# A change to a kernel

A Trainium2 kernel in raw Bass. Each change is traced through the code before it is run; then its result is given, and at the end why.

## The inputs

From the reference program:

~~~python
kernel_name = 'mk_decoder_preln_d1_seqx_r4_f9e012'
~~~

The reference program's inputs, by name, type and shape:

~~~text
x: float32 [1, 2048, 256]
ctx_1024: float32 [1, 1601, 256]
mask_BxSxS2_bf1: bool [1, 2048, 1601]
L0_attn_Wq: float32 [256, 256]
L0_attn_bq: float32 [256]
L0_attn_Wv: float32 [256, 256]
L0_attn_bv: float32 [256]
L0_attn_anomaly_matrix: float32 [256, 256]
L0_xattn_Wq: float32 [256, 256]
L0_xattn_Wkv: float32 [256, 512]
L0_xattn_Wo: float32 [256, 256]
L0_ffn_W1: float32 [4, 256, 1024]
L0_ffn_b1: float32 [4, 1024]
L0_ffn_W2: float32 [4, 1024, 256]
L0_ffn_b2: float32 [4, 256]
L0_ffn_Wg: float32 [256, 4]
L0_ffn_bg: float32 [4]
~~~

## The kernel

This version passes the check below. Parts that the changes do not touch are left out, as marked.

~~~python
from contextlib import ExitStack
import numpy as np
import concourse.bass as bass
from concourse import mybir
ALU = mybir.AluOpType
ACT = mybir.ActivationFunctionType
AX = mybir.AxisListType
F32 = mybir.dt.float32
F32R = mybir.dt.float32r
F16 = mybir.dt.float16
BF16 = mybir.dt.bfloat16
U8 = mybir.dt.uint8
I32 = mybir.dt.int32
U32 = mybir.dt.uint32
P = 128
N = 2048
D = 256
C = D // P
T = N // P
M = 1601
H = 4
HD = D // H
KB = 402
MP = 4 * KB
MC = -(-M // P)
MLAST = M - (MC - 1) * P
NB = N // 512
E = 4
DF = 1024
FC = DF // P
EPS = 1e-5
PAD_BIAS = -3.38e38
MAX_CAP = 3.0e38
MASKED = 3.4e38
REGION = N + P
SPARE = E * REGION
REC = D + 4
BLOCKS = T + E - 1
XROWS = SPARE + E * P
V_TOP = 4096.0
SELF_TOP = 16384.0
P_TOP = 16384.0
XHALF = 2 * 512
RING = 4
NOBODY = 65536.0
WE = 2 * C * DF
NG = -(-MC // 4)
XG = [range(4 * g, min(4 * g + 4, MC)) for g in range(NG)]
BANKS = {("x", 2, 2): 0, ("x", 2, 3): 1, ("xn",): 2, ("x", 3, 0): 0, ("xq",): 2, ("qs",): 2,
# ... lines 50 to 53 left out
def stage_of(use):
    if use[0] in ("s", "sum"):
        return 0
    if use[0] in ("xn", "xq", "qs") or (use[0] == "x" and (use[1] < 2 or use[1:] in ((2, 0), (2, 1)))):
        return 1
    return 2
def build(nc, io):
    with ExitStack() as ctx:
        emit(nc, io, ctx)
def emit(nc, io, ctx):
    def sb(name, shape, dt, on=None):
        return (on or ctx).enter_context(nc.sbuf_tensor(name, shape, dt))
    def sem(name):
        return ctx.enter_context(nc.semaphore(name))
    u_dram = nc.dram_tensor("u_dram", [T, P, 2 * C, P], F32, kind="Internal").ap()
    rows_dram = nc.dram_tensor("rows_dram", [XROWS, REC], F32, kind="Internal").ap()
    w1_dram = nc.dram_tensor("w1_dram", [2, T, P, 512], F32, kind="Internal").ap()
    w2_dram = nc.dram_tensor("w2_dram", [2, T, P, 512], F32, kind="Internal").ap()
    scores = ctx.enter_context(nc.psum_tensor("scores", [P, 4, 512], F32))
    flip = ctx.enter_context(nc.psum_tensor("flip", [P, 3, 512], F32))
    self_out = flip[:, 2, :]
    cross_out = ctx.enter_context(nc.psum_tensor("cross_out", [P, 512], F32))
# ... lines 76 to 119 left out
    vals_self = sb("vals_self", [P, T, 2, D], F16, keep)
    exp_self = sb("exp_self", [P, N], F32, keep)
    ps_self = sb("ps_self", [P, 4, 2, 512], F16, keep)
    constants_set = sem("constants_set")
    x_rows_loaded = [sem(f"x_rows_loaded{g}") for g in range(4)]
    biases_loaded = sem("biases_loaded")
    pro = ExitStack()
    w_raw = sb("w_raw", [P, 3, C, D], F32, pro)
    w_self = sb("w_self", [P, 3, 2, C, D], F32R, pro)
    x_all = sb("x_all", [P, T, D], F32, pro)
    mixed = sb("mixed", [P, 2, 2, C, D], F32R, pro)
    mixed_bias = sb("mixed_bias", [P, 2, C], F32, pro)
    u_out = sb("u_out", [P, 4, 2 * C, P], F32R, pro)
    v_tmp = sb("v_tmp", [P, 2, D], F32, pro)
    v_bound = sb("v_bound", [P, 6], F32, pro)
    bound16 = sb("bound16", [P, 1], BF16, pro)
    stats_pro = sb("stats_pro", [P, T, 6], F32, pro)
    mv_pro = sb("mv_pro", [P, T, 2], F32, pro)
    var_eps = sb("var_eps", [P, T], F32, pro)
    rstd_pro = sb("rstd_pro", [P, T], F32, pro)
    std_pro = sb("std_pro", [P, T], F32, pro)
    norm_eps = sb("norm_eps", [P, T], F32, pro)
    norm_inv = sb("norm_inv", [P, T], F32, pro)
    row_scale = sb("row_scale", [P, T], F32, pro)
    bq_col = sb("bq_col", [P, C], F32, pro)
    bv_row = sb("bv_row", [P, D], F32, pro)
    pro.close()
    keys_cross = sb("keys_cross", [P, 2, H, MP], F32R, keep)
    vals_cross = sb("vals_cross", [P, MC, H, 2, HD], F16, keep)
    pro2 = ExitStack()
    w2_raw = sb("w2_raw", [P, 4, C, D], F32, pro2)
    wk_dup = sb("wk_dup", [P, 2, C, H, 2, HD], F32R, pro2)
    wv_cross = sb("wv_cross", [P, 2, C, D], F32R, pro2)
    ctx_raw = sb("ctx_raw", [P, C, KB], F32, pro2)
    ctx_t = sb("ctx_t", [P, 2, C, MP], F32R, pro2)
    v_f32 = sb("v_f32", [P, MC, D], F32, pro2)
    v_max = sb("v_max", [P, 2, 4], F32, pro2)
    v_top = sb("v_top", [P, 2], F32, pro2)
    pro2.close()
    loop = ExitStack()
    u_tile = sb("u_tile", [P, 2 * C, P], F32R, loop)
    x_tile = sb("x_tile", [P, D], F32, loop)
    w_piece = sb("w_piece", [P, 2, 512], F32R, loop)
    w_high = sb("w_high", [P, 2, 512], F32R, loop)
    mask_tile = sb("mask_tile", [P, M], U8, loop)
    mask_bias = sb("mask_bias", [P, MP], BF16, loop)
# ... lines 166 to 211 left out
    pro_flipped = sem("pro_flipped")
    pro_xt_hi = sem("pro_xt_hi")
    pro_xt_lo = sem("pro_xt_lo")
    wq_flipped = sem("wq_flipped")
    mixed_ready = sem("mixed_ready")
    mixed_hi = sem("mixed_hi")
    mixed_lo = sem("mixed_lo")
    bias_mixed = sem("bias_mixed")
    mixed_bias_set = sem("mixed_bias_set")
    pro_u_ready = sem("pro_u_ready")
    u_hi_ready = sem("u_hi_ready")
    u_lo_ready = sem("u_lo_ready")
    u_stored = sem("u_stored")
    pro_v_ready = sem("pro_v_ready")
    pro_v_biased = sem("pro_v_biased")
    pro_v_hi = sem("pro_v_hi")
    bound_step = sem("bound_step")
    bound_summed = sem("bound_summed")
    bound_rooted = sem("bound_rooted")
    self_scale_step = sem("self_scale_step")
    pro_v_lo = sem("pro_v_lo")
    prologue_done = sem("prologue_done")
    cross_w_loaded = sem("cross_w_loaded")
    cross_w_hi = sem("cross_w_hi")
    cross_w_lo = sem("cross_w_lo")
    ctx_loaded = sem("ctx_loaded")
    ctx_hi = sem("ctx_hi")
    ctx_lo = sem("ctx_lo")
    cross_k_ready = sem("cross_k_ready")
    cross_k_hi = sem("cross_k_hi")
    cross_k_lo = sem("cross_k_lo")
    cross_v_ready = sem("cross_v_ready")
    cross_v_copied = sem("cross_v_copied")
    v_max_part = sem("v_max_part")
    v_top_ready = sem("v_top_ready")
    norm_step = sem("norm_step")
    v_pool_step = sem("v_pool_step")
    v_scale_step = sem("v_scale_step")
# ... lines 250 to 349 left out
    def bank(use):
        return BANKS[use]
    GROUPS = N // 512
    def value_chunks(n):
        return range(MC * n // (2 * H), MC * (n + 1) // (2 * H))
    block = ctx.enter_context(nc.Block())
    CONSTANTS = 15
    MIDDLE = 5
    def run_pipeline(eng, body, tiles=1):
        for j in (0, 1, 2):
            body(j, j)
        with eng.Fori(3, T - tiles, tiles) as j:
            for n in range(tiles):
                body(j + n, MIDDLE)
        for j in (T - 1, T, T + 1):
            body(j, j)
    def run_blocks(eng, body):
        for b in range(RING + 1):
            body(b, b)
        with eng.Fori(RING + 1, BLOCKS - 1 - RING, RING) as b:
            for n in range(RING):
                body(b + n, RING + 1 + n)
        for b in (BLOCKS - 2, BLOCKS - 1, BLOCKS):
            body(b, b)
    @block.sync
    def _(sp):
# ... lines 376 to 381 left out
        sp.dma_start(bq_col[:, :], io["bq"].rearrange("(c p) -> p c", p=P), allow_slow_non_contiguous=True).then_inc(biases_loaded, 16)
        sp.dma_start(bv_row[:, :], bass.AP(io["bv"].tensor, 0, [[0, P], [1, D]])).then_inc(biases_loaded, 16)
        sp.dma_start(bg_row[:, :], bass.AP(io["bg"].tensor, 0, [[0, P], [1, E]])).then_inc(biases_loaded, 16)
        sp.dma_start(wg[:, :, :], io["Wg"].rearrange("(c p) e -> p c e", p=P)).then_inc(biases_loaded, 16)
        wkv = io["Wkv"].rearrange("(c p) n -> p c n", p=P)
        sp.dma_start(w2_raw[:, 0, :, :], wkv[:, :, 0:D]).then_inc(cross_w_loaded, 16)
        sp.dma_start(w2_raw[:, 1, :, :], wkv[:, :, D:2 * D]).then_inc(cross_w_loaded, 16)
        sp.dma_start(w2_raw[:, 2, :, :], io["xWq"].rearrange("(c p) n -> p c n", p=P)).then_inc(cross_w_loaded, 16)
        sp.dma_start(w2_raw[:, 3, :, :], io["Wo"].rearrange("(c p) n -> p c n", p=P)).then_inc(cross_w_loaded, 16)
        def store_u(g):
            sp.wait_ge(u_lo_ready, C * (g + 1))
            sp.wait_ge(u_hi_ready, C * (g + 1))
            sp.dma_start(u_dram[4 * g:4 * g + 4].rearrange("t p c s -> p t c s"), u_out[:, :, :, :].bitcast(F32)).then_inc(u_stored, 16)
        ctx_v = io["ctxT"].rearrange("(c p) m -> p c m", p=P)
        for g in range(GROUPS):
            lo, hi = g * KB, min((g + 1) * KB, M)
            if g:
                sp.wait_ge(ctx_lo, g)
            sp.dma_start(ctx_raw[:, :, 0:hi - lo], ctx_v[:, :, lo:hi]).then_inc(ctx_loaded, 16)
            if g:
                store_u(g - 1)
        store_u(GROUPS - 1)
        sp.wait_ge(u_stored, 16 * GROUPS)
        sp.wait_ge(cross_w_lo, 4)
        def loads_a(t):
            sp.dma_start(u_tile[:, :, :].bitcast(F32), u_dram[bass.ds(t, 1), :, :, :].rearrange("a p c s -> p (a c) s")).then_inc(u_loaded, 16)
        def loads_x(t):
            sp.dma_start(x_tile[:, :], io["x"][bass.ds(t * P, P), :]).then_inc(x_loaded, 16)
        def loads_m(t):
            sp.dma_start(mask_tile[:, :], io["mask"][bass.ds(t * P, P), :]).then_inc(mask_loaded, 16)
        w1_pieces = io["W1"].rearrange("e (q r) (s f) -> (e q) (r s) f", q=4, s=2)
        w2_pieces = io["W2"].rearrange("e (q r p) d -> (e q) p r d", q=4, p=P)
        def load_piece(t):
            sp.dma_start(w_piece[:, 0, :].bitcast(F32), w1_pieces[bass.ds(t, 1), :, :].rearrange("a p f -> p (a f)")).then_inc(piece_loaded, 16)
            sp.dma_start(w_piece[:, 1, :].bitcast(F32).rearrange("p (r d) -> p r d", r=2),
                         w2_pieces[bass.ds(t, 1), :, :, :].rearrange("a p r d -> p (a r) d")).then_inc(piece_loaded, 16)
        def keep_piece(t):
            for part, held in ((0, w_high), (1, w_piece)):
                sp.dma_start(w1_dram[part, bass.ds(t, 1), :, :].rearrange("a p f -> p (a f)"), held[:, 0, :].bitcast(F32)).then_inc(piece_kept, 16)
                sp.dma_start(w2_dram[part, bass.ds(t, 1), :, :].rearrange("a p f -> p (a f)"), held[:, 1, :].bitcast(F32)).then_inc(piece_kept, 16)
        regions = rows_dram[0:SPARE, :].rearrange("(e b p) c -> b p e c", e=E, p=P)
        def first_pads():
            sp.dma_start(regions[0, :, :, :], pads[:, :].unsqueeze(1).broadcast_to([P, E, REC])).then_inc(pads_out, 16)
        def pad_block(t):
            sp.wait_ge(pads_out, 16 * t)
            sp.dma_start(regions[bass.ds(t, 1), :, :, :].rearrange("a p e c -> p (a e) c"),
                         pads[:, :].unsqueeze(1).broadcast_to([P, E, REC])).then_inc(pads_out, 16)
# ... lines 429 to 459 left out
        def load_w1(e):
            whole = w1s[:, e * WE:(e + 1) * WE].bitcast(F32).rearrange("p (two c f) -> p two c f", two=2, c=C)
            for part in range(2):
                sp.dma_start(whole[:, part, :, :], w1_parts[part, e, :, :, :].rearrange("c p f -> p c f")).then_inc(w1_loaded, 16)
        def load_w2(e):
            whole = w2s[:, e * WE:(e + 1) * WE].bitcast(F32).rearrange("p (two q f) -> p two q f", two=2, q=4)
            for part in range(2):
                sp.dma_start(whole[:, part, :, :], w2_parts[part, e, :, :, :].rearrange("q p f -> p q f")).then_inc(w2_loaded, 16)
# ... lines 468 to 484 left out
        def load_rows(b, k):
            if k >= 1:
                sp.wait_ge(rows_loaded, 16 * b)
            row = sp.value_load(table[0:1, 0, bass.ds(b, 1)], min_val=0, max_val=XROWS - P)
            sp.dma_start(rows[:, k % RING, :], rows_dram[bass.ds(row, P), :]).then_inc(rows_loaded, 16)
        for b in range(2):
            load_rows(b, b)
        def blocks(b, k):
            if k < BLOCKS - 2:
                if k >= 2:
                    sp.wait_ge(f_base, b - 1)
                    sp.wait_ge(f_who, b - 1)
                load_rows(b + 2, k + 2)
# ... lines 498 to 500 left out
    def _(pool):
# ... lines 502 to 529 left out
        for g in range(4):
            if g == 2:
                pool.wait_ge(bound_step, 3)
                pool.tensor_tensor(v_bound[:, 2:3], v_bound[:, 1:2], plus_half[:, 0:1], ALU.pow).then_inc(bound_rooted, 1)
            cols = slice(4 * g, 4 * g + 4)
            pool.wait_ge(pro_var_ready, g + 1)
            pool.tensor_tensor(rstd_pro[:, cols], var_eps[:, cols], minus_half[:, cols], ALU.pow).then_inc(pro_powers, 1)
            pool.tensor_tensor(std_pro[:, cols], mv_pro[:, cols, 1], plus_half[:, cols], ALU.pow).then_inc(pro_powers, 1)
        pool.wait_ge(v_max_part, 4)
        pool.partition_all_reduce(v_max[:, 1, :], v_max[:, 0, :], P, bass.bass_isa.ReduceOp.max).then_inc(v_pool_step, 1)
# ... lines 540 to 593 left out
            def norm(b, k):
                pool.wait_ge(f_eps, b + 1)
                pool.tensor_tensor(rs_f[:, 1:2], rs_f[:, 0:1], minus_half[:, 0:1], ALU.pow).then_inc(f_rstd, 1)
                if k >= RING:
                    pool.wait_ge(f_stored, 16 * (b - RING + 1))
                pool.wait_ge(rows_loaded, 16 * (b + 1))
                pool.tensor_copy(who[:, k % RING, :], rows[:, k % RING, D:D + 1]).wait_op(constants_set, CONSTANTS, "sem-ge").then_inc(f_who, 1)
# ... lines 601 to 616 left out
    def _(pe):
        def three(out, lhs, rhs, first=True, last=True):
            n = 0
            for c in range(C):
                for a, b in ((0, 0), (0, 1), (1, 0)):
                    mm = pe.matmul(out, lhs(a, c), rhs(b, c), start=(n == 0 and first), stop=(n == 3 * C - 1 and last))
                    n += 1
            return mm
        def self_u(g):
            for o in range(C):
                if g == 0:
                    pe.wait_ge(mixed_lo, 2)
                    pe.wait_ge(bound_step, 3)
                    pe.wait_ge(mixed_bias_set, 2)
                pe.wait_ge(pro_xt_lo, C * (g + 1))
                if g:
                    pe.wait_ge(u_lo_ready, C * (g - 1) + o + 1)
                out = self_out if o == 0 else cross_out
                three(out[:, :], lambda a, c: mixed[:, 1, a, c, o * P:(o + 1) * P],
                      lambda b, c: keys_self[:, b, c, g * 512:(g + 1) * 512]).then_inc(pro_u_ready, 1)
        pe.wait_ge(constants_set, CONSTANTS)
        def flip_x_pro(g):
            for c in range(C):
                if g:
                    pe.wait_ge(rows_scaled, 4 * (g + 1))
                    pe.wait_ge(pro_xt_lo, C * (g - 1) + c + 1)
                for n in range(4):
                    if g == 0:
                        pe.wait_ge(rows_scaled, n + 1)
                    tr = pe.transpose(flip[:, c, n * P:(n + 1) * P], x_all[:, 4 * g + n, c * P:(c + 1) * P], ident[:, :])
                tr.then_inc(pro_flipped, 1)
# ... lines 648 to 658 left out
        def self_v(g):
            for n in range(4):
                if g == 0:
                    pe.wait_ge(self_w_lo, 3)
                pe.wait_ge(pro_xt_lo, C * (g + 1))
                if g and n % 2 == 0:
                    pe.wait_ge(pro_v_biased, 4 * (g - 1) + n + 2)
                three(scores[:, 2 + n // 2, (n % 2) * D:(n % 2 + 1) * D],
                      lambda a, c: keys_self[:, a, c, (4 * g + n) * P:(4 * g + n + 1) * P],
                      lambda b, c: w_self[:, 1, b, c, :]).then_inc(pro_v_ready, 1)
# ... lines 669 to 685 left out
        for o in range(C):
            n = 0
            for c in range(C):
                for part in range(2):
                    mm = pe.matmul(cross_out[:, 16 + o:17 + o], w_self[:, 0, part, c, o * P:(o + 1) * P].bitcast(F32),
                                   mixed_bias[:, 0, c:c + 1], start=(n == 0), stop=(n == 3))
                    n += 1
        mm.then_inc(bias_mixed, 1)
# ... lines 694 to 699 left out
        for m in range(MC):
            rows = P if m < MC - 1 else MLAST
            if m == 0:
                pe.wait_ge(cross_w_lo, 2)
            pe.wait_ge(ctx_lo, (m * P + rows - 1) // KB + 1)
            if m >= 2:
                pe.wait_ge(cross_v_copied, m - 1)
            three(flip[0:rows, m % 2, 0:D], lambda a, c: ctx_t[:, a, c, m * P:m * P + rows],
                  lambda b, c: wv_cross[:, b, c, :]).then_inc(cross_v_ready, 1)
        for g in range(4):
            for h in range(H):
# ... lines 711 to 714 left out
                else:
                    pe.wait_ge(pro_v_biased, 4 * GROUPS)
                three(scores[:, h, 0:KB], lambda a, c: wk_dup[:, a, c, h, :, :],
                      lambda b, c: ctx_t[:, b, c, g * KB:(g + 1) * KB]).then_inc(cross_k_ready, 1)
        pe.wait_ge(cross_k_lo, 4 * H)
        def self_scores(j, k, n):
            if n == 0:
                pe.wait_ge(u_loaded, 16 * (j + 1))
            if k >= 2:
                pe.wait_ge(cross_max_half if n < 2 else cross_max_ready, 4 * (j - 1))
            elif k == 1:
                pe.wait_ge(self_exp, 1 + n // 2)
            three(scores[:, n, :], lambda a, c: u_tile[:, a * C + c, :],
                  lambda b, c: keys_self[:, b, c, n * 512:(n + 1) * 512]).then_inc(scores_ready, 1)
        def self_flip(j, k, g):
            use = ("s", g)
            if g % 2 == 0:
                pe.wait_ge(self_exp, 2 * j + g // 2 + 1)
            for n in range(4):
                m = 4 * g + n
                tr = pe.transpose(flip[:, bank(use), n * P:(n + 1) * P], exp_self[:, m * P:(m + 1) * P], ident[:, :])
            tr.then_inc(self_flipped, 1)
        def self_values(j, k, g):
            pe.wait_ge(self_p_lo, 4 * j + g + 1)
            for n in range(4):
                m = 4 * g + n
                for a, b in ((0, 0), (0, 1), (1, 0)):
                    mm = pe.matmul(self_out[:, 0:D], ps_self[:, g, a, n * P:(n + 1) * P], vals_self[:, m, b, :],
                                   start=(m == 0 and a == 0 and b == 0), stop=(m == T - 1 and a == 1))
            mm.then_inc(self_p_used, 1)
        def cross_scores(j, k, h, half):
            if h == 0 and half == 0:
                pe.wait_ge(qt_ready, j)
            if h == 0 and k < T:
                pe.wait_ge(self_exp, 2 * j + half + 1)
            if h > 0 or k >= T:
                pe.wait_ge(cross_max_ready if half else cross_max_half, 4 * (j - 1) + h)
            for n in (2 * half, 2 * half + 1):
                for part in range(2):
                    mm = pe.matmul(scores[:, n, 0:KB], qt[:, h, :], keys_cross[:, part, h, n * KB:(n + 1) * KB],
                                   start=(part == 0), stop=(part == 1))
            mm.then_inc(cross_scores_ready, 1)
        def cross_flip(j, k, h, g):
            use = ("x", h, g)
            t = j - stage_of(use)
            if g % 2 == 0:
                pe.wait_ge(cross_exp_ready, 8 * t + 2 * h + g // 2 + 1)
            for n, m in enumerate(XG[g]):
                rows = P if m < MC - 1 else MLAST
                tr = pe.transpose(flip[0:rows, bank(use), n * P:(n + 1) * P], exp_cross[:, h % 2, m * P:m * P + rows], ident[:, :])
            tr.then_inc(cross_flipped, 1)
        def cross_values(j, k, h, g):
            t = j - (2 if (h, g) in ((2, 0), (2, 1)) else stage_of(("x", h, g)))
            pe.wait_ge(cross_p_lo, 16 * t + 4 * h + g + 1)
            if h == 0 and g == 0 and k >= 2:
                pe.wait_ge(o_summed, t)
            for n, m in enumerate(XG[g]):
                rows = P if m < MC - 1 else MLAST
                pe.matmul(cross_out[:, h * P:(h + 1) * P], ps_cross[0:rows, g, 0, n * P:(n + 1) * P],
                          vals_cross[0:rows, m, h, :, :], start=(m == 0), stop=False, skip_group_check=True)
                mm = pe.matmul(cross_out[:, h * P:h * P + HD], ps_cross[0:rows, g, 1, n * P:(n + 1) * P],
                               vals_cross[0:rows, m, h, 0, :], start=False, stop=(m == MC - 1), skip_group_check=True)
            mm.then_inc(cross_p_used, 1)
        def small(use, j, k, ready, value, filled, work):
            pe.wait_ge(ready, value)
            work(flip[:, bank(use), :]).then_inc(filled, 1)
        def flip_row(src):
            def work(out):
                for c in range(C):
                    tr = pe.transpose(out[:, c * P:(c + 1) * P], src[:, c * P:(c + 1) * P], ident[:, :])
                return tr
            return work
        def flip_queries(out):
            for h in range(H):
                tr = pe.transpose(out[:, h * P:(h + 1) * P], qs[:, h, :, :].bitcast(F32), ident[:, :])
            return tr
        def gate(out):
            for c in range(C):
                mm = pe.matmul(out[:, 0:E], x3t[:, c, :], wg[:, c, :], start=(c == 0), stop=(c == C - 1))
            return mm
        def rank(out):
            pe.matmul(out[:, 0:E], below[:, :], onehot16[:, :], start=True, stop=True)
            return pe.matmul(out[:, E:2 * E], ones[:, :], onehot16[:, :], start=True, stop=True)
# ... lines 798 to 956 left out
        def warm(count):
            for n in range(count):
                pe.transpose(scores[:, 3, 0:P], ident[:, :], ident[:, :])
# ... lines 960 to 962 left out
        def flip_x(b, k):
            pe.wait_ge(f_xn, b + 1)
            for c in range(C):
                tr = pe.transpose(self_out[:, c * P:(c + 1) * P], xn_f[:, c * P:(c + 1) * P], ident[:, :])
            tr.then_inc(f_x_flipped, 1)
# ... lines 968 to 1002 left out
    @block.scalar
    def _(act):
        def copy(out, in_, **kw):
            return act.activation(out, in_, ACT.Copy, **kw)
        act.wait_ge(self_w_loaded, 16 * 3)
        copy(w_self[:, 2, 0, :, :], w_raw[:, 2, :, :]).then_inc(self_w_hi, 1)
        act.wait_ge(wq_flipped, 1)
        copy(w_self[:, 0, 0, :, :], scores[:, 0, :].rearrange("p (c n) -> p c n", c=C)).then_inc(self_w_hi, 1)
        copy(w_self[:, 1, 0, :, :], w_raw[:, 1, :, :]).then_inc(self_w_hi, 1)
        def u_hi(g):
            for o in range(C):
                act.wait_ge(pro_u_ready, C * g + o + 1)
                if g:
                    act.wait_ge(u_stored, 16 * g)
                out = self_out if o == 0 else cross_out
                act.wait_ge(mixed_bias_set, 2)
                act.activation(u_out[:, :, o, :], out[:, :].rearrange("p (t s) -> p t s", t=4), ACT.Identity,
                               bias=mixed_bias[:, 1, o:o + 1]).then_inc(u_hi_ready, 1)
        def xt_hi_pro(g):
            for c in range(C):
                act.wait_ge(pro_flipped, C * g + c + 1)
                copy(keys_self[:, 0, c, g * 512:(g + 1) * 512], flip[:, c, :]).then_inc(pro_xt_hi, 1)
        xt_hi_pro(0)
        act.wait_ge(mixed_ready, 1)
        copy(mixed[:, 0, 0, :, :], scores[:, 1, :].rearrange("p (c n) -> p c n", c=C)).then_inc(mixed_hi, 1)
        act.wait_ge(mixed_ready, 2)
        copy(mixed[:, 1, 0, :, :], scores[:, 0, :].rearrange("p (c n) -> p c n", c=C), scale=1.0 / 16.0).then_inc(mixed_hi, 1)
        for g in range(GROUPS):
            if g < GROUPS - 1:
                xt_hi_pro(g + 1)
            for n in range(4):
                act.wait_ge(pro_v_biased, 4 * g + n + 1)
                act.wait_ge(self_scale_step, 2)
                act.activation(vals_self[:, 4 * g + n, 0, :], v_tmp[:, n % 2, :], ACT.Copy,
                               scale=self_scale[:, 0:1]).then_inc(pro_v_hi, 1)
            u_hi(g)
            if g == 0:
                act.wait_ge(cross_w_loaded, 64)
                for dup in range(2):
                    copy(wk_dup[:, 0, :, :, dup, :], w2_raw[:, 0, :, :].rearrange("p c (h d) -> p c h d", h=H)).then_inc(cross_w_hi, 1)
                for n, w in ((1, wv_cross), (2, wq_cross), (3, wo_cross)):
                    copy(w[:, 0, :, :], w2_raw[:, n, :, :]).then_inc(cross_w_hi, 1)
            act.wait_ge(ctx_loaded, 16 * (g + 1))
            act.wait_ge(v_scale_step, 1)
            copy(ctx_t[:, 0, :, g * KB:min((g + 1) * KB, M)], ctx_raw[:, :, 0:min(KB, M - g * KB)]).then_inc(ctx_hi, 1)
        for m in range(MC):
            rows = P if m < MC - 1 else MLAST
            act.wait_ge(cross_v_ready, m + 1)
            act.wait_ge(v_pool_step, 1)
            copy(v_f32[0:rows, m, :], flip[0:rows, m % 2, 0:D]).then_inc(cross_v_copied, 1)
        act.wait_ge(u_stored, 16 * GROUPS)
        act.wait_ge(u_lo_ready, C * GROUPS)
        act.wait_ge(pro_v_lo, 4 * GROUPS)
        for g in range(4):
            for h in range(H):
                act.wait_ge(cross_k_ready, H * g + h + 1)
                copy(keys_cross[:, 0, h, g * KB:(g + 1) * KB], scores[:, h, 0:KB]).then_inc(cross_k_hi, 1)
                if g >= 2:
                    for m in value_chunks(H * (g - 2) + h):
                        act.wait_ge(v_scale_step, 4)
                        act.activation(vals_cross[:, m, :, 0, :], v_f32[:, m, :].rearrange("p (h d) -> p h d", h=H), ACT.Copy,
                                       scale=v_scale[:, 0:1]).then_inc(cross_v_hi, 1)
        copy(barrier[:, 0:1], ident[:, 0:1]).then_inc(prologue_done, 1)
        act.wait_ge(prologue_done, 3)
        def piece_high(j):
            act.wait_ge(piece_loaded, 32 * (j + 1))
            copy(w_high[:, :, :], w_piece[:, :, :].bitcast(F32)).then_inc(piece_hi, 1)
        def cross_hi(j, k, h, g):
            use = ("x", h, g)
            t = j - stage_of(use)
            act.wait_ge(cross_flipped, 16 * t + 4 * h + g + 1)
            if h + g + k > 3 + 0:
                pass
            w = len(XG[g]) * P
            rows = P if g < NG - 1 else MLAST
            if not (k == 1 and h == 0):
                act.wait_ge(cross_p_used, 16 * t + 4 * h + g - 3)
            copy(ps_cross[0:rows, g, 0, 0:w], flip[0:rows, bank(use), 0:w]).then_inc(cross_p_hi, 1)
        def self_hi(j, k, g):
            act.wait_ge(self_flipped, 4 * j + g + 1)
            if k >= 1:
                act.wait_ge(self_p_used, 4 * j + g - 3)
            copy(ps_self[:, g, 0, :], flip[:, bank(("s", g)), :], scale=P_TOP).then_inc(self_p_hi, 1)
        def body(j, k):
            a, b, c = k < T, 1 <= k <= T, k >= 2
            if c:
                cross_hi(j, k, 2, 2)
            if b:
                act.wait_ge(xn_flipped, j)
                copy(xt[:, 0, :, :], flip[:, bank(("xn",)), 0:D].rearrange("p (c s) -> p c s", c=C)).then_inc(xt_hi, 1)
            if c:
                cross_hi(j, k, 2, 3)
            if a:
                piece_high(j)
            if b:
                act.wait_ge(q_ready, j)
                if k >= 2:
                    act.wait_ge(q_flipped, j - 1)
                copy(qs[:, :, 0, :], flip[:, bank(("xq",)), 0:D].rearrange("p (h d) -> p h d", h=H)).then_inc(qs_hi, 1)
            if c:
                cross_hi(j, k, 3, 0)
# ... lines 1104 to 1128 left out
            if c:
                act.wait_ge(o_flipped, j - 1)
                copy(ot[:, 0, :, :], flip[:, bank(("o",)), 0:D].rearrange("p (c s) -> p c s", c=C)).then_inc(ot_hi, 1)
            if b:
                cross_hi(j, k, 0, 0)
# ... lines 1134 to 1142 left out
            if c:
                act.wait_ge(x3_flipped, j - 1)
                if k > 2:
                    act.wait_ge(gate_ready, j - 2)
                copy(x3t[:, :, :], flip[:, bank(("x3",)), 0:D].rearrange("p (c s) -> p c s", c=C)).then_inc(x3t_ready, 1)
            if b:
                cross_hi(j, k, 1, 2)
# ... lines 1150 to 1157 left out
        def self_exps(j, k, half):
            if half == 0:
                act.wait_ge(self_max, j + 1)
                if k >= 1:
                    act.wait_ge(self_p_used, 4 * j)
                    act.wait_ge(x1_ready, j)
            banks = slice(half * NB // 2, (half + 1) * NB // 2)
            act.activation(exp_self[:, half * N // 2:(half + 1) * N // 2].rearrange("p (n s) -> p n s", n=NB // 2),
                           scores[:, banks, :], ACT.Exp, bias=sneg[:, 0:1],
                           accum_out=sden[:, half:half + 1]).then_inc(self_exp, 1)
        def cross_exp(j, k, h, half):
            if half == 0:
                act.wait_ge(cross_max_ready, 4 * (j - 1) + h + 1)
                if h == 0 and k >= 2:
                    act.wait_ge(o_step, 3 * (j - 1))
            cols = slice(XHALF, MP) if half else slice(0, XHALF)
            act.activation(exp_cross[:, h % 2, cols], exp_cross[:, h % 2, cols], ACT.Exp, bias=xneg[:, h % 2, 1:2],
                           scale=-1.0, accum_out=xden[:, half, h:h + 1]).then_inc(cross_exp_ready, 1)
        run_pipeline(act, body, 2)
        copy(barrier[:, 0:1], ident[:, 0:1]).then_inc(attention_done, 1)
        act.wait_ge(attention_done, 3)
        def blocks(b, k):
            def x_hi_f(b):
                act.wait_ge(f_x_flipped, b + 1)
                copy(xt_f[:, 0, :, :], self_out[:, 0:D].rearrange("p (c s) -> p c s", c=C)).then_inc(f_xt_hi, 1)
            def gelu(b, n):
                act.wait_ge(f_bias, 2 * b + n + 1)
                cols = slice(n * 512, (n + 1) * 512)
                act.activation(hidden[:, cols], hidden[:, cols], ACT.Gelu).then_inc(f_gelu, 1)
            if k == 0:
                x_hi_f(0)
            if k >= 1:
                for n in range(2):
                    act.wait_ge(f_h_flipped, 2 * (b - 1) + n + 1)
                    if k >= 2:
                        act.wait_ge(f_y, b - 1)
                    copy(ht[:, 0, 4 * n:4 * n + 4, :], flip[:, n, :].rearrange("p (c s) -> p c s", c=4)).then_inc(f_ht_hi, 1)
            if k < BLOCKS:
                gelu(b, 0)
# ... lines 1197 to 1202 left out
    def _(dve):
        def low(out, full, hi):
            return dve.tensor_tensor(out, full, hi, ALU.subtract)
        def statistics_pro(g):
            tiles = range(4 * g, 4 * g + 4)
            dve.wait_ge(x_rows_loaded[g], 16)
            for t in tiles:
                dve.bn_stats(stats_pro[:, t, :], x_all[:, t, :]).then_inc(pro_stats, 1)
            dve.wait_ge(pro_stats, 8 * g + 4)
            for t in tiles:
                dve.bn_aggr(mv_pro[:, t, :], stats_pro[:, t, :]).then_inc(pro_stats, 1)
            dve.wait_ge(pro_stats, 8 * g + 8)
            dve.tensor_scalar(var_eps[:, 4 * g:4 * g + 4], mv_pro[:, 4 * g:4 * g + 4, 1], EPS, None, ALU.add).then_inc(pro_var_ready, 1)
        def scale_rows(g):
            cols = slice(4 * g, 4 * g + 4)
            dve.wait_ge(pro_powers, 2 * g + 2)
            dve.scalar_tensor_tensor(out=norms[:, cols], in0=rstd_pro[:, cols], scalar=float(D) ** 0.5, in1=std_pro[:, cols],
                                     op0=ALU.mult, op1=ALU.mult).then_inc(norm_step, 1)
            dve.wait_ge(norm_step, 4 * g + 1)
            dve.tensor_scalar(norm_eps[:, cols], norms[:, cols], 1e-9, None, ALU.add).then_inc(norm_step, 1)
            dve.wait_ge(norm_step, 4 * g + 2)
            dve.reciprocal(norm_inv[:, cols], norm_eps[:, cols]).then_inc(norm_step, 1)
            dve.wait_ge(norm_step, 4 * g + 3)
            dve.tensor_tensor(row_scale[:, cols], norm_inv[:, cols], rstd_pro[:, cols], ALU.mult).then_inc(norm_step, 1)
            dve.wait_ge(norm_step, 4 * g + 4)
            for t in range(4 * g, 4 * g + 4):
                dve.tensor_scalar(x_all[:, t, :], x_all[:, t, :], mv_pro[:, t, 0:1], row_scale[:, t:t + 1],
                                  ALU.subtract, ALU.mult).then_inc(rows_scaled, 1)
        def xt_lo_pro(g):
            for c in range(C):
                dve.wait_ge(pro_xt_hi, C * g + c + 1)
                low(keys_self[:, 1, c, g * 512:(g + 1) * 512], flip[:, c, :],
                    keys_self[:, 0, c, g * 512:(g + 1) * 512].bitcast(F32)).then_inc(pro_xt_lo, 1)
        def u_lo(g):
            for o in range(C):
                dve.wait_ge(u_hi_ready, C * g + o + 1)
                out = self_out if o == 0 else cross_out
                dve.scalar_tensor_tensor(out=u_out[:, :, C + o, :], in0=out[:, :].rearrange("p (t s) -> p t s", t=4),
                                         scalar=mixed_bias[:, 1, o:o + 1], in1=u_out[:, :, o, :].bitcast(F32), op0=ALU.add,
                                         op1=ALU.subtract).then_inc(u_lo_ready, 1)
        dve.memset(ctx_t[:, :, :, M:MP].bitcast(F32), 0.0).then_inc(v_scale_step, 1)
        statistics_pro(0)
        statistics_pro(1)
        scale_rows(0)
        dve.wait_ge(self_w_hi, 1)
        low(w_self[:, 2, 1, :, :], w_raw[:, 2, :, :], w_self[:, 2, 0, :, :].bitcast(F32)).then_inc(self_w_lo, 1)
        dve.wait_ge(self_w_hi, 2)
        low(w_self[:, 0, 1, :, :], scores[:, 0, :].rearrange("p (c n) -> p c n", c=C),
            w_self[:, 0, 0, :, :].bitcast(F32)).then_inc(self_w_lo, 1)
        xt_lo_pro(0)
        dve.wait_ge(self_w_hi, 3)
        low(w_self[:, 1, 1, :, :], w_raw[:, 1, :, :], w_self[:, 1, 0, :, :].bitcast(F32)).then_inc(self_w_lo, 1)
        dve.wait_ge(mixed_hi, 1)
        low(mixed[:, 0, 1, :, :], scores[:, 1, :].rearrange("p (c n) -> p c n", c=C),
            mixed[:, 0, 0, :, :].bitcast(F32)).then_inc(mixed_lo, 1)
        dve.tensor_tensor_reduce(v_tmp[:, :, :].rearrange("p c n -> p (c n)"), w_raw[:, 1, :, :].rearrange("p c n -> p (c n)"),
# ... lines 1259 to 1266 left out
        dve.wait_ge(bias_mixed, 1)
        dve.tensor_copy(mixed_bias[:, 0, :], cross_out[:, 8:8 + C]).then_inc(mixed_bias_set, 1)
        dve.wait_ge(bound_summed, 1)
        dve.tensor_copy(v_bound[:, 1:2], cross_out[:, 0:1]).then_inc(bound_step, 1)
        dve.wait_ge(bias_mixed, 2)
        dve.tensor_scalar(mixed_bias[:, 1, :], cross_out[:, 16:16 + C], 1.0 / 16.0, None, ALU.mult).then_inc(mixed_bias_set, 1)
        dve.wait_ge(biases_loaded, 64)
        for g in range(GROUPS):
            if g < GROUPS - 1:
                xt_lo_pro(g + 1)
            if g < GROUPS - 2:
                statistics_pro(g + 2)
            if g == 0:
# ... lines 1280 to 1289 left out
            for n in range(4):
# ... lines 1291 to 1296 left out
                if n % 2:
                    for m in (n - 1, n):
                        dve.wait_ge(pro_v_hi, 4 * g + m + 1)
                        dve.wait_ge(pro_v_biased, 4 * g + m + 1)
                        dve.scalar_tensor_tensor(out=vals_self[:, 4 * g + m, 1, :], in0=v_tmp[:, m % 2, :], scalar=self_scale[:, 0:1],
                                                 in1=vals_self[:, 4 * g + m, 0, :], op0=ALU.mult,
                                                 op1=ALU.subtract).then_inc(pro_v_lo, 1)
            if g < GROUPS - 2:
                scale_rows(g + 2)
            u_lo(g)
            if g == 0:
                for dup in range(2):
                    dve.wait_ge(cross_w_hi, dup + 1)
                    for c in range(C):
                        op = low(wk_dup[:, 1, c, :, dup, :], w2_raw[:, 0, c, :].rearrange("p (h d) -> p h d", h=H),
                                 wk_dup[:, 0, c, :, dup, :].bitcast(F32))
                    if dup:
                        op.then_inc(cross_w_lo, 1)
            if g == 1:
                for n, w in ((1, wv_cross), (2, wq_cross), (3, wo_cross)):
                    dve.wait_ge(cross_w_hi, 2 + n)
                    low(w[:, 1, :, :], w2_raw[:, n, :, :], w[:, 0, :, :].bitcast(F32)).then_inc(cross_w_lo, 1)
            dve.wait_ge(ctx_hi, g + 1)
            cols = slice(g * KB, min((g + 1) * KB, M))
            low(ctx_t[:, 1, :, cols], ctx_raw[:, :, 0:min(KB, M - g * KB)], ctx_t[:, 0, :, cols].bitcast(F32)).then_inc(ctx_lo, 1)
        dve.wait_ge(u_stored, 16 * GROUPS)
        for g in range(4):
            for h in range(H):
                if g == 0:
                    dve.wait_ge(cross_v_copied, MC)
                    dve.tensor_reduce(v_max[:, 0, h:h + 1], v_f32[:, MC * h // H:MC * (h + 1) // H, :], AX.XY, ALU.max,
                                      apply_absolute_value=True).then_inc(v_max_part, 1)
                dve.wait_ge(cross_k_hi, H * g + h + 1)
                cols = slice(g * KB, (g + 1) * KB)
                low(keys_cross[:, 1, h, cols], scores[:, h, 0:KB], keys_cross[:, 0, h, cols].bitcast(F32)).then_inc(cross_k_lo, 1)
                if g == 1 and h == H - 1:
                    dve.wait_ge(v_pool_step, 2)
                    dve.tensor_reduce(v_top[:, 0:1], v_max[:, 1, :], AX.X, ALU.max).then_inc(v_top_ready, 1)
# ... lines 1335 to 1353 left out
        def cross_lo(j, k, h, g):
            use = ("x", h, g)
            t = j - stage_of(use)
            w = len(XG[g]) * P
            rows = P if g < NG - 1 else MLAST
            dve.wait_ge(cross_p_hi, 16 * t + 4 * h + g + 1)
            low(ps_cross[0:rows, g, 1, 0:w], flip[0:rows, bank(use), 0:w], ps_cross[0:rows, g, 0, 0:w]).then_inc(cross_p_lo, 1)
        def self_lo(j, k, g):
            dve.wait_ge(self_p_hi, 4 * j + g + 1)
            dve.scalar_tensor_tensor(out=ps_self[:, g, 1, :], in0=flip[:, bank(("s", g)), :], scalar=P_TOP,
                                     in1=ps_self[:, g, 0, :], op0=ALU.mult, op1=ALU.subtract).then_inc(self_p_lo, 1)
        def part_max(j, k, n):
            dve.wait_ge(scores_ready, 4 * j + n + 1)
            dve.tensor_reduce(smax[:, n:n + 1], scores[:, n, :], AX.X, ALU.max).then_inc(max_part, 1)
        def cross_max(j, k, h, half):
# ... lines 1369 to 1374 left out
            else:
                dve.wait_ge(cross_max_half, 4 * (j - 1) + h + 1)
            cols = slice(2 * half * KB, 2 * (half + 1) * KB)
            dve.tensor_tensor_reduce(exp_cross[:, h % 2, cols].rearrange("p (n s) -> p n s", n=2),
                                     scores[:, 2 * half:2 * half + 2, 0:KB],
                                     mask_bias[:, cols].rearrange("p (n s) -> p n s", n=2), -1.0,
                                     xneg[:, h % 2, 0:1] if half else MAX_CAP, ALU.add, ALU.min,
                                     xneg[:, h % 2, half:half + 1]).wait_op(constants_set, CONSTANTS, "sem-ge").then_inc(cross_max_ready if half else cross_max_half, 1)
        def body(j, k):
# ... lines 1384 to 1388 left out
            if b:
                dve.wait_ge(xt_hi, j)
                low(xt[:, 1, :, :], flip[:, bank(("xn",)), 0:D].rearrange("p (c s) -> p c s", c=C),
                    xt[:, 0, :, :].bitcast(F32)).then_inc(xt_lo, 1)
            if a:
# ... lines 1394 to 1397 left out
            if b:
                dve.wait_ge(qs_hi, j)
                low(qs[:, :, 1, :], flip[:, bank(("xq",)), 0:D].rearrange("p (h d) -> p h d", h=H),
                    qs[:, :, 0, :].bitcast(F32)).then_inc(qs_lo, 1)
            if a:
# ... lines 1403 to 1440 left out
            if c:
                dve.wait_ge(ot_hi, j - 1)
                low(ot[:, 1, :, :], flip[:, bank(("o",)), 0:D].rearrange("p (c s) -> p c s", c=C),
                    ot[:, 0, :, :].bitcast(F32)).then_inc(ot_lo, 1)
            if a:
# ... lines 1446 to 1521 left out
            def after(n):
                dve.wait_ge(gate_step, 6 * (j - 2) + n)
# ... lines 1524 to 1545 left out
        def ranks(j, k):
            dve.wait_ge(rank_ready, j - 1)
            dve.tensor_tensor(rank_e[:, :], flip[:, bank(("rank",)), 0:E], seen[:, :], ALU.add).then_inc(rank_added, 1)
            dve.wait_ge(rank_added, j - 1)
            dve.tensor_tensor(seen[:, :], flip[:, bank(("rank",)), E:2 * E], seen[:, :], ALU.add).then_inc(rank_used, 1)
        def destination(j, k):
            dve.tensor_tensor_reduce(gsc[:, 5, :], rank_e[:, :], onehot[:, :], 1.0, 0.0, ALU.mult, ALU.add,
                                     dest[:, 0:1]).then_inc(dest_step, 1)
            dve.wait_ge(dest_step, j - 1)
            if k > 2:
                dve.wait_ge(routed, 16 * (j - 2))
            dve.tensor_copy(dest_i[:, :], dest[:, :]).then_inc(dest_ready, 1)
# ... lines 1558 to 1560 left out
        def step(op):
            steps[0] += 1
            op.then_inc(table_step, 1)
            dve.wait_ge(table_step, steps[0])
# ... lines 1565 to 1580 left out
        for n, width in ((1, DF), (2, D), (3, WE)):
            step(dve.tensor_scalar(tab[:, 3 + n, :], tab[:, 0, :], float(E - 1), float(width), ALU.min, ALU.mult))
            dve.tensor_copy(table[:, n, :], tab[:, 3 + n, :]).then_inc(table_ready, 1)
        dve.wait_ge(table_ready, 4)
# ... lines 1585 to 1599 left out
        def normalise(b, k):
            dve.wait_ge(f_rstd, b + 1)
            if k >= 1:
                dve.wait_ge(f_x_flipped, b)
            dve.tensor_scalar(xn_f[:, :], rows[:, k % RING, 0:D], mv_f[:, 0:1], rs_f[:, 1:2], ALU.subtract,
                              ALU.mult).then_inc(f_xn, 1)
        def blocks(b, k):
            def x_lo_f(b):
                dve.wait_ge(f_xt_hi, b + 1)
                low(xt_f[:, 1, :, :], self_out[:, 0:D].rearrange("p (c s) -> p c s", c=C),
                    xt_f[:, 0, :, :].bitcast(F32)).then_inc(f_xt_lo, 1)
# ... lines 1611 to 1647 left out
def kernel(**inputs):
# ... lines 1649 to 1652 left out
    def array(name):
        return _np.asarray(inputs[name])
# ... lines 1655 to 1675 left out
    for name, a in laid_out.items():
        arrays[name] = _np.ascontiguousarray(a)
        io[name] = nc.dram_tensor(name, arrays[name].shape, _mybir.dt.from_np(arrays[name].dtype), kind="ExternalInput").ap()
    io["out"] = nc.dram_tensor("out", (N, D), F32, kind="ExternalOutput").ap()
# ... lines 1680 to 1683 left out
~~~

## The check

Each version is built for the chip and then run in the instruction-level simulator with its race detector on. The run must end, and the outputs must be finite and agree with the reference within bounds. A version can fail by a data race, a semaphore race, a deadlock, NaN or inf, wrong values, a read of memory that it has not written, or a refusal by the build. The simulator fills memory that was never written with NaN and refuses most reads of bytes that still belong to an earlier tile.

## Change 1, to the kernel above

~~~diff
--- before.py
+++ after.py
@@ -129,7 +129,7 @@
     x_all = sb("x_all", [P, T, D], F32, pro)
     mixed = sb("mixed", [P, 2, 2, C, D], F32R, pro)
     mixed_bias = sb("mixed_bias", [P, 2, C], F32, pro)
-    u_out = sb("u_out", [P, 4, 2 * C, P], F32R, pro)
+    u_out = sb("u_out", [P, 2, 4, 2 * C, P], F32R, pro)
     v_tmp = sb("v_tmp", [P, 2, D], F32, pro)
     v_bound = sb("v_bound", [P, 6], F32, pro)
     bound16 = sb("bound16", [P, 1], BF16, pro)
@@ -150,7 +150,7 @@
     w2_raw = sb("w2_raw", [P, 4, C, D], F32, pro2)
     wk_dup = sb("wk_dup", [P, 2, C, H, 2, HD], F32R, pro2)
     wv_cross = sb("wv_cross", [P, 2, C, D], F32R, pro2)
-    ctx_raw = sb("ctx_raw", [P, C, KB], F32, pro2)
+    ctx_raw = sb("ctx_raw", [P, 3, C, KB], F32, pro2)
     ctx_t = sb("ctx_t", [P, 2, C, MP], F32R, pro2)
     v_f32 = sb("v_f32", [P, MC, D], F32, pro2)
     v_max = sb("v_max", [P, 2, 4], F32, pro2)
@@ -221,7 +221,7 @@
     pro_u_ready = sem("pro_u_ready")
     u_hi_ready = sem("u_hi_ready")
     u_lo_ready = sem("u_lo_ready")
-    u_stored = sem("u_stored")
+    u_stored = [sem(f"u_stored{g}") for g in range(2)]
     pro_v_ready = sem("pro_v_ready")
     pro_v_biased = sem("pro_v_biased")
     pro_v_hi = sem("pro_v_hi")
@@ -234,7 +234,7 @@
     cross_w_loaded = sem("cross_w_loaded")
     cross_w_hi = sem("cross_w_hi")
     cross_w_lo = sem("cross_w_lo")
-    ctx_loaded = sem("ctx_loaded")
+    ctx_loaded = [sem(f"ctx_loaded{g}") for g in range(4)]
     ctx_hi = sem("ctx_hi")
     ctx_lo = sem("ctx_lo")
     cross_k_ready = sem("cross_k_ready")
@@ -391,17 +391,18 @@
         def store_u(g):
             sp.wait_ge(u_lo_ready, C * (g + 1))
             sp.wait_ge(u_hi_ready, C * (g + 1))
-            sp.dma_start(u_dram[4 * g:4 * g + 4].rearrange("t p c s -> p t c s"), u_out[:, :, :, :].bitcast(F32)).then_inc(u_stored, 16)
+            sp.dma_start(u_dram[4 * g:4 * g + 4].rearrange("t p c s -> p t c s"), u_out[:, g % 2, :, :, :].bitcast(F32)).then_inc(u_stored[g % 2], 16)
         ctx_v = io["ctxT"].rearrange("(c p) m -> p c m", p=P)
         for g in range(GROUPS):
             lo, hi = g * KB, min((g + 1) * KB, M)
-            if g:
-                sp.wait_ge(ctx_lo, g)
-            sp.dma_start(ctx_raw[:, :, 0:hi - lo], ctx_v[:, :, lo:hi]).then_inc(ctx_loaded, 16)
-            if g:
-                store_u(g - 1)
-        store_u(GROUPS - 1)
-        sp.wait_ge(u_stored, 16 * GROUPS)
+            if g == 3:
+                store_u(0)
+                sp.wait_ge(ctx_lo, 1)
+            sp.dma_start(ctx_raw[:, g % 3, :, 0:hi - lo], ctx_v[:, :, lo:hi]).then_inc(ctx_loaded[g], 16)
+        for g in range(1, GROUPS):
+            store_u(g)
+        sp.wait_ge(u_stored[0], 16 * GROUPS // 2)
+        sp.wait_ge(u_stored[1], 16 * GROUPS // 2)
         sp.wait_ge(cross_w_lo, 4)
         def loads_a(t):
             sp.dma_start(u_tile[:, :, :].bitcast(F32), u_dram[bass.ds(t, 1), :, :, :].rearrange("a p c s -> p (a c) s")).then_inc(u_loaded, 16)
@@ -1012,11 +1013,11 @@
         def u_hi(g):
             for o in range(C):
                 act.wait_ge(pro_u_ready, C * g + o + 1)
-                if g:
-                    act.wait_ge(u_stored, 16 * g)
+                if g >= 2:
+                    act.wait_ge(u_stored[g % 2], 16 * (g // 2))
                 out = self_out if o == 0 else cross_out
                 act.wait_ge(mixed_bias_set, 2)
-                act.activation(u_out[:, :, o, :], out[:, :].rearrange("p (t s) -> p t s", t=4), ACT.Identity,
+                act.activation(u_out[:, g % 2, :, o, :], out[:, :].rearrange("p (t s) -> p t s", t=4), ACT.Identity,
                                bias=mixed_bias[:, 1, o:o + 1]).then_inc(u_hi_ready, 1)
         def xt_hi_pro(g):
             for c in range(C):
@@ -1042,15 +1043,16 @@
                     copy(wk_dup[:, 0, :, :, dup, :], w2_raw[:, 0, :, :].rearrange("p c (h d) -> p c h d", h=H)).then_inc(cross_w_hi, 1)
                 for n, w in ((1, wv_cross), (2, wq_cross), (3, wo_cross)):
                     copy(w[:, 0, :, :], w2_raw[:, n, :, :]).then_inc(cross_w_hi, 1)
-            act.wait_ge(ctx_loaded, 16 * (g + 1))
+            act.wait_ge(ctx_loaded[g], 16)
             act.wait_ge(v_scale_step, 1)
-            copy(ctx_t[:, 0, :, g * KB:min((g + 1) * KB, M)], ctx_raw[:, :, 0:min(KB, M - g * KB)]).then_inc(ctx_hi, 1)
+            copy(ctx_t[:, 0, :, g * KB:min((g + 1) * KB, M)], ctx_raw[:, g % 3, :, 0:min(KB, M - g * KB)]).then_inc(ctx_hi, 1)
         for m in range(MC):
             rows = P if m < MC - 1 else MLAST
             act.wait_ge(cross_v_ready, m + 1)
             act.wait_ge(v_pool_step, 1)
             copy(v_f32[0:rows, m, :], flip[0:rows, m % 2, 0:D]).then_inc(cross_v_copied, 1)
-        act.wait_ge(u_stored, 16 * GROUPS)
+        act.wait_ge(u_stored[0], 16 * GROUPS // 2)
+        act.wait_ge(u_stored[1], 16 * GROUPS // 2)
         act.wait_ge(u_lo_ready, C * GROUPS)
         act.wait_ge(pro_v_lo, 4 * GROUPS)
         for g in range(4):
@@ -1237,8 +1239,8 @@
             for o in range(C):
                 dve.wait_ge(u_hi_ready, C * g + o + 1)
                 out = self_out if o == 0 else cross_out
-                dve.scalar_tensor_tensor(out=u_out[:, :, C + o, :], in0=out[:, :].rearrange("p (t s) -> p t s", t=4),
-                                         scalar=mixed_bias[:, 1, o:o + 1], in1=u_out[:, :, o, :].bitcast(F32), op0=ALU.add,
+                dve.scalar_tensor_tensor(out=u_out[:, g % 2, :, C + o, :], in0=out[:, :].rearrange("p (t s) -> p t s", t=4),
+                                         scalar=mixed_bias[:, 1, o:o + 1], in1=u_out[:, g % 2, :, o, :].bitcast(F32), op0=ALU.add,
                                          op1=ALU.subtract).then_inc(u_lo_ready, 1)
         dve.memset(ctx_t[:, :, :, M:MP].bitcast(F32), 0.0).then_inc(v_scale_step, 1)
         statistics_pro(0)
@@ -1318,8 +1320,9 @@
                     low(w[:, 1, :, :], w2_raw[:, n, :, :], w[:, 0, :, :].bitcast(F32)).then_inc(cross_w_lo, 1)
             dve.wait_ge(ctx_hi, g + 1)
             cols = slice(g * KB, min((g + 1) * KB, M))
-            low(ctx_t[:, 1, :, cols], ctx_raw[:, :, 0:min(KB, M - g * KB)], ctx_t[:, 0, :, cols].bitcast(F32)).then_inc(ctx_lo, 1)
-        dve.wait_ge(u_stored, 16 * GROUPS)
+            low(ctx_t[:, 1, :, cols], ctx_raw[:, g % 3, :, 0:min(KB, M - g * KB)], ctx_t[:, 0, :, cols].bitcast(F32)).then_inc(ctx_lo, 1)
+        dve.wait_ge(u_stored[0], 16 * GROUPS // 2)
+        dve.wait_ge(u_stored[1], 16 * GROUPS // 2)
         for g in range(4):
             for h in range(H):
                 if g == 0:
~~~

### Trace

1. The hunks in order.
 - `u_out` gains a slot dimension of 2, from 8192 to 16384 bytes per partition, in `pro`.
 - `ctx_raw` gains a slot dimension of 3, from 3216 to 9648 bytes, in `pro2`.
 - `u_stored` becomes two semaphores and `ctx_loaded` four.
 - SP: stores read `u_out[:, g % 2]`; loads fill slot `g % 3`; the `ctx_lo` wait remains only at g = 3; `store_u(0)` moves before the fourth load, the rest after it; the final wait is split.
 - ACT `u_hi`: the store wait starts at g = 2, on `u_stored[g % 2]`; the output is slotted.
 - ACT: the context copy waits on `ctx_loaded[g]` and reads slot `g % 3`; the later `u_stored` wait is split.
 - DVE: `u_lo` is slotted, the context `low` reads the slot, and the wait before `keys_cross` is split.

2. Layout of the growth, from the start of `pro`: `w_raw` 6144, `w_self` 12288, `x_all` 16384, `mixed` 8192 and `mixed_bias` 16 give 43024. `u_out` now covers 43024 to 59408 and `v_tmp` runs to 61456. The small buffers and `bv_row` (24+2+384+128+384+8+1024 = 1954) end `pro` near 63410, under 100 bytes more if padded to 32.
 After `pro.close()`, `keys_cross` takes 2·4·1608·4 = 51456 and `vals_cross` 13·4·2·64·2 = 13312, so `pro2` starts at 64768. Does the larger `pro` reach into `pro2`, which SP fills at the start (`w2_raw`, `ctx_raw`)? No: about 63500 is below 64768.

3. The larger `u_out`, and `v_tmp` behind it, now lie under more of `vals_cross`. Can a value written there overtake a reader? ACT first writes `keys_cross` and `vals_cross` after `act.wait_ge(u_stored[0], 16 * GROUPS // 2)`, its twin, `u_lo_ready` at 8 and `pro_v_lo` at 16. With GROUPS = 4 each store wait is 32, which is two stores of 16 on each semaphore. All four store reads, every `u_lo` and every read of `v_tmp` by `pro_v_lo` are behind those waits. DVE has the same pair of waits, and its `keys_cross` low also waits on `cross_k_hi`. The printed writers are ordered.

4. Space. `pro2` is now 8192+8192+4096+9648+25728+13312+40 = 69208, so its peak is 64768+69208 = 133976 above the start of `pro`. Below it are `vals_self` 16384, `exp_self` 8192, `ps_self` 8192 and some of the tensors of lines 76 to 119, which are left out (`keys_self`, used as two parts of 2·2048 fp32, would be 32768). The total cannot be formed. With `wq_cross`, `wo_cross` and small constants, an estimate is about 210 KB against the Trainium skill's SBUF page figure of about 208 KiB usable, 212992 bytes. This stays a risk of a few KiB, not a finding. The change adds 6432 bytes to this peak.

5. `u_out` slots by hand.
 - g = 0: ACT writes slot 0, u_hi_ready 1 and 2; DVE writes its low half, u_lo_ready 1 and 2; store 0 raises `u_stored[0]`.
 - g = 1: ACT writes slot 1 with no store wait, and nobody has used slot 1.
 - g = 2: `act.wait_ge(u_stored[0], 16)`, so store 0 has finished reading slot 0.
 - g = 3: `act.wait_ge(u_stored[1], 16)`, so store 1 is done.
 DVE's writes `u_out[:, g % 2, :, C + o, :]` follow `u_hi_ready` at 2g+o+1, raised by an ACT instruction behind the store wait, so they inherit the order.

6. The removed wait at g = 1 also implied that `u_lo(0)` had read PSUM. Does anything lose that order? PE overwrites `self_out` or `cross_out` only after `pe.wait_ge(u_lo_ready, C * (g - 1) + o + 1)`: for g = 1, o = 0 that is 1, and for o = 1 it is 2. ACT's reads wait on `pro_u_ready` 3 and 4. Can ACT and DVE meet in one bank? For a given o, DVE waits for `u_hi_ready` of that o, raised when ACT's read completes, so the two reads of a bank are serial. Closed by the PE wait.

7. Two stores share each `u_stored` semaphore. The Trainium skill's DMA page warns that two DMAs in flight on one semaphore can fill a wait early. Can store 2 help satisfy the wait for 16? Store 2 is issued after `u_lo_ready` 6 and `u_hi_ready` 6, both of which come after ACT has passed the wait for 16 in `u_hi(2)`. Store 3 stands likewise behind `u_hi(3)` and the wait on `u_stored[1]`. Stores 0 and 2, or 1 and 3, are therefore never in flight together, and the final waits for 32 need every increment.

8. Context loads. g = 0, 1, 2 go to slots 0, 1, 2 at once, each with its own `ctx_loaded[g]`, so concurrent completions cannot mix. g = 3 reuses slot 0 after `sp.wait_ge(ctx_lo, 1)`. DVE raises it after its read of slot 0, itself behind `dve.wait_ge(ctx_hi, 1)`, which ACT raises after its own read. Both readers are covered. Widths are 402, 402, 402 and 1601 − 1206 = 395; each reader uses `min(KB, M - g * KB)`, the same range as `lo:hi`, so no unwritten column is read.

9. Deadlock question: SP now issues store 1 after the fourth load. That load needs `u_lo_ready` 2, `u_hi_ready` 2 and `ctx_lo` 1, all produced in trip g = 0 of ACT and DVE; these need `ctx_loaded[0]`, already issued, and no store. Then store 1 needs trip 1, which needs `ctx_loaded[1]` only. `u_hi(2)` needs store 0 and `u_hi(3)` needs store 1; the copy of g = 3 needs load 3, issued before both. Store 3 needs `u_lo_ready` 8, raised in trip 3. The chain has no back edge.

10. SP no longer waits for `ctx_lo` 2 and 3. Do its following loads lean on them? `u_tile`, `x_tile` and `w_piece` lie in bytes 0 to 7168 of the old `pro2`, inside `w2_raw` (8192). Its last readers are covered by `sp.wait_ge(cross_w_lo, 4)`. `mask_tile` at 11264 is over `wk_dup`; the place that calls its load is left out, and those offsets are unchanged. `ctx_t` and `v_f32` move by 6432 under the loop's buffers; printed ACT work on those buffers starts behind `prologue_done` at 3.

11. Operands. `u_out[:, g % 2, :, o, :]` is still [P, 4, 128] and `ctx_raw[:, g % 3, :, 0:w]` still [P, 2, w]; partitions stay dim 0. The store source keeps shape [P, 4, 4, 128] and the DRAM side is unchanged. The change adds four semaphores. All printed uses of the two renamed semaphores are indexed.

12. Weighing: no ordering fault appears. The riskiest new access is the fourth load into slot 0 of `ctx_raw`, closed by `sp.wait_ge(ctx_lo, 1)`. The reuse of `u_out` is closed by `act.wait_ge(u_stored[g % 2], 16 * (g // 2))`. The remaining doubt is the SBUF peak, which the left-out tensors decide. The forecast is a pass.

Verdict before the run: it passes the check (chance of passing: 84 in 100).

### Result

The version passed the check.

## Why change 1 passed

A near version failed with a semaphore race:

~~~text
SemaphoreRace: Activation (I-6422) waits for semaphore $125 u_stored >= 16, which can be met by SP (I-72) (incremented it to 16) and also by SP (I-77) (incremented it to 32): on hardware the wait may pass after either.
~~~

From that version to this one:

~~~diff
--- before.py
+++ after.py
@@ -222,5 +222,5 @@
     u_hi_ready = sem("u_hi_ready")
     u_lo_ready = sem("u_lo_ready")
-    u_stored = sem("u_stored")
+    u_stored = [sem(f"u_stored{g}") for g in range(2)]
     pro_v_ready = sem("pro_v_ready")
     pro_v_biased = sem("pro_v_biased")
@@ -392,5 +392,5 @@
             sp.wait_ge(u_lo_ready, C * (g + 1))
             sp.wait_ge(u_hi_ready, C * (g + 1))
-            sp.dma_start(u_dram[4 * g:4 * g + 4].rearrange("t p c s -> p t c s"), u_out[:, g % 2, :, :, :].bitcast(F32)).then_inc(u_stored, 16)
+            sp.dma_start(u_dram[4 * g:4 * g + 4].rearrange("t p c s -> p t c s"), u_out[:, g % 2, :, :, :].bitcast(F32)).then_inc(u_stored[g % 2], 16)
         ctx_v = io["ctxT"].rearrange("(c p) m -> p c m", p=P)
         for g in range(GROUPS):
@@ -402,5 +402,6 @@
         for g in range(1, GROUPS):
             store_u(g)
-        sp.wait_ge(u_stored, 16 * GROUPS)
+        sp.wait_ge(u_stored[0], 16 * GROUPS // 2)
+        sp.wait_ge(u_stored[1], 16 * GROUPS // 2)
         sp.wait_ge(cross_w_lo, 4)
         def loads_a(t):
@@ -1014,5 +1015,5 @@
                 act.wait_ge(pro_u_ready, C * g + o + 1)
                 if g >= 2:
-                    act.wait_ge(u_stored, 16 * (g - 1))
+                    act.wait_ge(u_stored[g % 2], 16 * (g // 2))
                 out = self_out if o == 0 else cross_out
                 act.wait_ge(mixed_bias_set, 2)
@@ -1051,5 +1052,6 @@
             act.wait_ge(v_pool_step, 1)
             copy(v_f32[0:rows, m, :], flip[0:rows, m % 2, 0:D]).then_inc(cross_v_copied, 1)
-        act.wait_ge(u_stored, 16 * GROUPS)
+        act.wait_ge(u_stored[0], 16 * GROUPS // 2)
+        act.wait_ge(u_stored[1], 16 * GROUPS // 2)
         act.wait_ge(u_lo_ready, C * GROUPS)
         act.wait_ge(pro_v_lo, 4 * GROUPS)
@@ -1320,5 +1322,6 @@
             cols = slice(g * KB, min((g + 1) * KB, M))
             low(ctx_t[:, 1, :, cols], ctx_raw[:, g % 3, :, 0:min(KB, M - g * KB)], ctx_t[:, 0, :, cols].bitcast(F32)).then_inc(ctx_lo, 1)
-        dve.wait_ge(u_stored, 16 * GROUPS)
+        dve.wait_ge(u_stored[0], 16 * GROUPS // 2)
+        dve.wait_ge(u_stored[1], 16 * GROUPS // 2)
         for g in range(4):
             for h in range(H):
~~~

The easiest place to break is the reuse of `u_out` by `u_hi(2)`. ACT has no store wait at g = 1, so SP can issue store 1 while store 0 is still in flight. ACT must then learn that store 0 alone has finished reading slot 0.

The near version put both stores on one `u_stored` and waited `16 * (g - 1)`, which is 16 at g = 2. The message says this wait can be met by I-72 (to 16) and by I-77 (to 32). They are likely stores 0 and 1; the message does not name them so. The Trainium skill's DMA page states the rule: with two DMAs in flight on one semaphore, the increments of one can fill the other's wait, and it advises one semaphore per in-flight slot.

The passing version has `act.wait_ge(u_stored[g % 2], 16 * (g // 2))`. Stores 0 and 2 share a semaphore, but store 2 needs `u_hi_ready` 6, which ACT raises only after that wait for 16. Stores 1 and 3 stand the same way.

In the starting kernel one `u_stored` was safe because `u_hi(g)` waited `16 * g`, so no store was issued before the previous one had completed.

The fourth load into `ctx_raw` slot 0 is held by `sp.wait_ge(ctx_lo, 1)`, and `ctx_loaded` has one semaphore per load.

On a chip. No chip run of this version is shown, and a pass in the simulator leaves that open.

The trace in hindsight. The forecast was right. Step 7 decided it: it names the shared-semaphore hazard and closes it through `u_hi_ready` 6.

Step 9 has two false phrases. "issued before both" is wrong for load 3: SP issues it after `store_u(0)` and before store 1. "needs `ctx_loaded[1]` only" is wrong for store 1: `u_hi(1)` and `u_lo(1)` stand before the context waits of trip 1, so of the context loads store 1 depends on `ctx_loaded[0]`, through trip 0. Neither error makes a cycle.

The byte sums of steps 2 and 4 recount correctly. The "about 210 KB" of step 4 was a guess resting on left-out tensors; the pass settles that the build accepts the space. Step 10 also leaned on left-out load calls.

To carry over. When double-buffering a DMA source removes the wait that kept successive stores apart, check whether two stores can now be in flight on one semaphore, and that every increment a slot's wait does not count is ordered after that wait or after the increments it counts.
